# A change to a kernel

A Trainium2 kernel in raw Bass. Each change is traced through the code before it is run; then its result is given, and at the end why.

## The inputs

From the reference program:

~~~python
kernel_name = 'mk_gnn_preln_d1_gnn_r8_6ca9d3'
_drawn_inputs = setup_inputs
def setup_inputs(seed: int=0):
    np.random.seed(seed)
    _w = jnp.asarray
    def _rec_inputs():
        import jax
        import jax.numpy as jnp
        _gk = jax.random.key(seed)
        x = -0.000202 + 1 * jax.random.normal(jax.random.fold_in(_gk, 1), (12500, 64), jnp.float32)
        src = jax.random.randint(jax.random.fold_in(_gk, 2), (200000,), 0, 12500, jnp.int32)
        dst = jnp.minimum((12500 * jax.random.uniform(jax.random.fold_in(_gk, 3), (200000,)) ** 2.0).astype(jnp.int32), 99999)
        _o = jnp.argsort(dst, stable=True)
        src = src[_o]
        dst = dst[_o]
        edge_attr_32 = 0.000196303 + 1.00016 * jax.random.normal(jax.random.fold_in(_gk, 11), (200000, 32), jnp.float32)
        return (x, src, dst, edge_attr_32)
    x, src, dst, edge_attr_32 = _rec_inputs()
    def _L0_gnn_setup():
        import jax, jax.numpy as jnp
        import numpy as np
        N, D, E, ED, L = (12500, 64, 100000, 32, 5)
        LN_EPS = 1e-05
        def _leaky(x):
            return jax.nn.leaky_relu(x, negative_slope=0.1)
        key = jax.random.key(seed)
        ks = jax.random.split(key, 16)
        s = 0.05
        return {'x': jax.random.normal(ks[0], (N, D), dtype=jnp.float32), 'edge_index': jax.random.randint(ks[1], (2, E), 0, N, dtype=jnp.int64), 'edge_attr': jax.random.normal(ks[2], (E, ED), dtype=jnp.float32), 'W1': jax.random.normal(ks[3], (L, D, 2 * D), dtype=jnp.float32) * s, 'b1': jnp.zeros((L, 2 * D), dtype=jnp.float32), 'W2': jax.random.normal(ks[4], (L, 2 * D, D), dtype=jnp.float32) * s, 'b2': jnp.zeros((L, D), dtype=jnp.float32), 'We1': jax.random.normal(ks[5], (L, ED, D), dtype=jnp.float32) * s, 'be1': jnp.zeros((L, D), dtype=jnp.float32), 'We2': jax.random.normal(ks[6], (L, D, D), dtype=jnp.float32) * s, 'be2': jnp.zeros((L, D), dtype=jnp.float32), 'res_w': jnp.ones((L,), dtype=jnp.float32), 'dot_scale': jnp.ones((L,), dtype=jnp.float32), 'ln_g': jnp.ones((L, D), dtype=jnp.float32), 'ln_b': jnp.zeros((L, D), dtype=jnp.float32)}
    _L0_gnn_all = _L0_gnn_setup()
    _L0_gnn_in = {k: v for k, v in _L0_gnn_all.items() if k in ('W1', 'b1', 'W2', 'b2', 'We1', 'be1', 'We2', 'be2', 'res_w', 'dot_scale', 'ln_g', 'ln_b')}
    del _L0_gnn_all
    return {'x': x, 'src': src, 'dst': dst, 'edge_attr_32': edge_attr_32, 'L0_gnn_W1': _L0_gnn_in['W1'], 'L0_gnn_b1': _L0_gnn_in['b1'], 'L0_gnn_W2': _L0_gnn_in['W2'], 'L0_gnn_b2': _L0_gnn_in['b2'], 'L0_gnn_We1': _L0_gnn_in['We1'], 'L0_gnn_be1': _L0_gnn_in['be1'], 'L0_gnn_We2': _L0_gnn_in['We2'], 'L0_gnn_be2': _L0_gnn_in['be2'], 'L0_gnn_res_w': _L0_gnn_in['res_w'], 'L0_gnn_dot_scale': _L0_gnn_in['dot_scale'], 'L0_gnn_ln_g': _L0_gnn_in['ln_g'], 'L0_gnn_ln_b': _L0_gnn_in['ln_b']}
def setup_inputs(seed=0):
    import zlib
    import numpy as np
    out = dict(_drawn_inputs(seed))
    spreads = {'L0_gnn_b1': (0.0, 0.1),
     'L0_gnn_b2': (0.0, 0.1),
     'L0_gnn_be1': (0.0, 0.1),
     'L0_gnn_be2': (0.0, 0.1),
     'L0_gnn_res_w': (1.0, 0.2),
     'L0_gnn_dot_scale': (1.0, 0.2),
     'L0_gnn_ln_g': (1.0, 0.2),
     'L0_gnn_ln_b': (0.0, 0.1)}
    factors = {}
    for name, (base, spread) in spreads.items():
        noise = np.random.default_rng([zlib.crc32(name.encode()), seed]).standard_normal(out[name].shape)
        drawn = base * np.exp(spread * noise) if base else spread * noise
        out[name] = jnp.asarray(drawn.astype(out[name].dtype))
    for name, factor in factors.items():
        out[name] = (out[name] * factor).astype(out[name].dtype)
    return out
~~~

## The kernel

This version passes the check below. Parts that the changes do not touch are left out, as marked.

~~~python
from contextlib import ExitStack
import concourse.bass as bass
from concourse import mybir
F32 = mybir.dt.float32
I32 = mybir.dt.int32
ALU = mybir.AluOpType
ACT = mybir.ActivationFunctionType
P = 128
TILE = 128
HALF = 512
GROUP = 1024
TPG = GROUP // TILE
TPH = HALF // TILE
RING = 4
WIN = 128
SUB = 4
TN = 448
ROWS = TN // SUB
SLOPE = 0.1
EPS = 1e-5
def sizes(n_nodes, n_edges):
    tiles = -(-n_nodes // (2 * TN))
    tiles += tiles % 2
    tiles = max(tiles, 4)
    groups = -(-n_edges // (GROUP * RING)) * RING
    return tiles, 2 * TN * tiles, groups
def build(nc, a, N, D, E, ED, L):
    NT, NPAD, NG = sizes(N, E)
    NHALF = NPAD // 2
    NPAIR = NT // 2
    IT = NG // RING
    H = 2 * D
    FW = NPAD // TN
    NC = NG * TPG
# ... lines 35 to 39 left out
    h_rows = [nc.dram_tensor(f"h_rows{p}", (NPAD, D), F32, kind="Internal").ap() for p in range(2)]
    with ExitStack() as ctx:
        def sb(name, shape, dt=F32):
            return ctx.enter_context(nc.sbuf_tensor(name, shape, dt))
        def bank(name):
            return ctx.enter_context(nc.psum_tensor(name, [P, 512], F32))
        def sem(name):
            return ctx.enter_context(nc.semaphore(name))
        state = sb("state", [D, NPAD + WIN])
        x_packed = sb("x_packed", [P, NHALF])
# ... lines 50 to 55 left out
        center = sb("center", [D, 3 * D])
        center_both = sb("center_both", [P, P])
        spread = sb("spread", [P, P])
# ... lines 59 to 66 left out
        eps = sb("eps", [P, 1])
        warm = sb("warm", [P, 1])
        far_sum = sb("far_sum", [P, 1])
        node_w = sb("node_w", [P, H + 2 * D + 1])
        ln_w = sb("ln_w", [P, 2])
        edge_w = sb("edge_w", [P, 2 * P + D + 3])
        scale = sb("scale", [P, 1])
# ... lines 74 to 88 left out
        square = sb("square", [P, 2, TN])
        std = sb("std", [P, TN])
        rstd = sb("rstd", [P, TN])
        normed = sb("normed", [P, TN])
        y_sum = sb("y_sum", [P, 2, TN])
        y_act = sb("y_act", [P, 2, TN])
        h_out = sb("h_out", [ROWS, 2 * SUB * D])
        final = sb("final", [P, TN])
        banks = [bank(f"bank{i}") for i in range(8)]
        cent_ps = e_ps = banks[0:2]
        y_ps = hid_ps = banks[2:4]
        h_ps = banks[4:6]
        var_ps = far_ps = banks[6]
        win_ps = [banks[7], banks[4]]
        tile_ps = [banks[5], banks[6]]
        x_head_landed, start_landed, dst_landed = sem("x_head_landed"), sem("start_landed"), sem("dst_landed")
        planned, plan_product, plan_ready = sem("planned"), sem("plan_product"), sem("plan_ready")
        filled, consts_ready, column_ready, eps_ready, table_ready = (
            sem("filled"), sem("consts_ready"), sem("column_ready"), sem("eps_ready"), sem("table_ready"))
        prep, counted, totalled, flag_ready = sem("prep"), sem("counted"), sem("totalled"), sem("flag_ready")
        node_w_landed, ln_landed, edge_w_landed = sem("node_w_landed"), sem("ln_landed"), sem("edge_w_landed")
# ... lines 110 to 123 left out
        cent_ready, square_ready, var_ready, std_ready, rstd_ready, norm_ready, low_ready, high_ready = (
            sem("cent_ready"), sem("square_ready"), sem("var_ready"), sem("std_ready"),
            sem("rstd_ready"), sem("norm_ready"), sem("low_ready"), sem("high_ready"))
        y_biased = sem("y_biased")
        y_ready, y_acted, h_ready, h_biased = sem("y_ready"), sem("y_acted"), sem("h_ready"), sem("h_biased")
        h_stored = sem("h_stored")
        affine_ready, final_ready = sem("affine_ready"), sem("final_ready")
        packed_moved = sem("packed_moved")
        passed = {e: sem(f"passed_{e}") for e in ("sp", "pool", "pe", "dve")}
        block = ctx.enter_context(nc.Block())
        ds = bass.ds
        assert 2 * NC + 2 * NG <= TPG * TN
        far_pick_flat = far_pick[:, :, :].rearrange("p t w -> p (t w)")
        def scratch(n):
            return far_pick_flat[:, n * NC:(n + 1) * NC]
        def own_wait(eng, name):
            eng.sem_inc(passed[name], 1)
        def low(t):
            return state[:, ds(t * 2 * TN, TN)]
        def high(t):
            return state[:, ds(t * 2 * TN + TN, TN)]
        def one(table, n):
            return table[ds(n, 1)].rearrange("a p c -> (a p) c")
        def rounds(eng, first, edges):
            first()
            with eng.Fori(0, L - 1) as l:
                edges(l, False)
            edges(L - 1, True)
        def rounds_by_parity(eng, first, edges):
            first()
            pairs = (L - 1) // 2
            if pairs:
                with eng.Fori(0, pairs) as p:
                    for parity in range(2):
                        edges(2 * p + parity, False, parity)
            for l in range(2 * pairs, L):
                edges(l, l == L - 1, l % 2)
        def node_tiles(eng, step):
            def peeled(t):
                step(t, t % 2, t + 2 < NT, 0 <= t + 1 < NT, 0 <= t < NT, t > 0)
            for t in range(-2, 2):
                peeled(t)
            if NPAIR > 2:
                with eng.Fori(1, NPAIR - 1) as i:
                    for j in range(2):
                        step(2 * i + j, j, True, True, True, True)
            for t in range(NT - 2, NT + 1):
                peeled(t)
        def edge_groups(eng, group):
            def iteration(i, afters):
                go = eng.value_load(tile_go[0:1, ds(i, 1)], min_val=0, max_val=1)
                t = eng.value_load(tile_at[0:1, ds(i, 1)], min_val=0, max_val=NT - 1)
                def step(body):
                    with eng.If(go > 0):
                        body(t)
                for u in range(RING):
                    group(i, u, afters[u], step)
            with eng.Fori(0, IT - 1) as i:
                iteration(i, [2] * RING)
            iteration(IT - 1, [min(2, RING - 1 - u) for u in range(RING)])
        def other_tiles(eng, body):
            begin = eng.value_load(tiles_in_loop[0:1, 0:1], min_val=0, max_val=NT - 1)
            with eng.Fori(begin, NT) as t:
                body(t)
        def if_far(eng, body):
            count = eng.value_load(far_count[0:1, 0:1], min_val=0, max_val=NG * GROUP)
            with eng.If(count > 0):
                body()
        @block.sync
        def _(sp):
# ... lines 194 to 205 left out
            def load(g, u):
                sp.dma_start(src[:, u, :], one(a["src_tiles"], g)).then_inc(src_landed[u], 16)
                sp.dma_start(attr[:, u, :], one(a["attr_t"], g)).then_inc(attr_landed[u], 16)
            for u in range(RING):
                load(u, u)
            def store_h(k, t, parity):
                sp.wait_ge(h_biased, k * NT + t + 1)
                for side in range(2):
                    to = h_rows[parity][ds(t * 2 * TN + side * TN, TN), :]
                    sp.dma_start(to.rearrange("(p s) f -> p (s f)", s=SUB),
                                 h_out[:, side * SUB * D:(side + 1) * SUB * D]).then_inc(h_stored, 16)
            def store_y(t):
                sp.wait_ge(final_ready, t + 1)
                sp.dma_start(a["y"][:, ds(t * TN, TN)], final[:, :]).then_inc(packed_moved, 16)
            def first():
                store_h(0, 0, 0)
                with sp.Fori(1, NT) as t:
                    store_h(0, t, 0)
                sp.wait_ge(plan_ready, 2)
            def far_pass(l):
                with sp.Fori(0, NG) as g:
                    sp.wait_ge(far_added, (l * NG + g) * FW + 1)
                    sp.dma_start(far_src[:, :], one(a["src_tiles"], g)).then_inc(far_src_landed, 16)
                    sp.dma_start(far_attr[:, :], one(a["attr_t"], g)).then_inc(far_attr_landed, 16)
                sp.wait_ge(far_added, (l + 1) * NG * FW + 1)
                own_wait(sp, "sp")
            def edges(l, last, parity):
                sp.dma_start(ln_w[:, :], one(a["ln_pack"], l)).then_inc(ln_landed, 16)
                if not last:
                    sp.dma_start(node_w[:, :], one(a["node_pack"], l + 1)).then_inc(node_w_landed, 16)
                def store(t):
                    if last:
                        store_y(t)
                    else:
                        store_h(l + 1, t, 1 - parity)
                def group(i, u, after, step):
                    if after == 2 and not (isinstance(i, int) and i == IT - 1):
                        sp.wait_ge(msg_ready, l * NG + i * RING + u + 1)
                        load(i * RING + RING + u, u)
                    elif not last:
                        sp.wait_ge(msg_ready, l * NG + i * RING + u + 1)
                        load(u, u)
                    if u == RING - 1:
                        step(store)
                edge_groups(sp, group)
                if not last:
                    sp.wait_ge(added, 2 * NG * (l + 1) + 1)
                    own_wait(sp, "sp")
                if_far(sp, lambda: far_pass(l))
                if not last:
                    sp.dma_start(edge_w[:, :], one(a["edge_pack"], l + 1)).then_inc(edge_w_landed, 16)
                other_tiles(sp, store)
            rounds_by_parity(sp, first, edges)
            sp.wait_ge(packed_moved, 32 + 16 * NT)
        @block.gpsimd
        def _(pool):
            pool.iota(column_i[:, :], pattern=[[1, TN]], base=0, channel_multiplier=0).then_inc(column_ready, 1)
            pool.iota(part_i[:, :], pattern=[[0, 1]], base=0, channel_multiplier=1).then_inc(column_ready, 1)
            pool.wait_ge(filled, 11)
            pool.affine_select(out=center_both[:, :], in_=center_both[:, :], compare_op=ALU.not_equal,
                               fill=1.0 - 1.0 / D, base=0, pattern=[[-1, P]], channel_multiplier=1
                               ).then_inc(consts_ready, 1)
            for c in (0, 2):
                part = center[:, c * D:(c + 1) * D]
                pool.affine_select(out=part, in_=part, compare_op=ALU.not_equal, fill=1.0 - 1.0 / D,
                                   base=0, pattern=[[-1, D]], channel_multiplier=1).then_inc(consts_ready, 1)
            def gathers(table, index, to, landed, tiles=TPG):
                for j in range(TPH):
                    for side in range(2):
                        t, at = side * TPH + j, (2 * j + side) * D
                        if t >= tiles:
                            continue
                        pool.indirect_dma_start(
                            to[:, at:at + D], None, table,
                            bass.IndirectOffsetOnAxis(ap=index[:, t:t + 1], axis=0)).then_inc(landed(t), 16)
            def far_pass(l, table):
                with pool.Fori(0, NG) as g:
                    pool.wait_ge(far_src_landed, 16 * (l * NG + g + 1))
                    own_wait(pool, "pool")
                    gathers(table, far_src, far_rows, lambda t: far_rows_landed[t % 4])
            def edges(l, last, parity):
                table = h_rows[parity]
                pool.wait_ge(h_stored, 32 * NT * (l + 1))
                own_wait(pool, "pool")
                def group(i, u, tiles):
                    pool.wait_ge(src_landed[u], 16 * (l * IT + i + 1))
                    own_wait(pool, "pool")
                    gathers(table, src[:, u, :], rows[:, u, :], lambda t: rows_landed[u], tiles)
                with pool.Fori(0, IT - 1) as i:
                    for u in range(RING):
                        group(i, u, TPG)
                for u in range(RING):
                    group(IT - 1, u, last_tiles[u])
                pool.wait_ge(plan_ready, 2)
                own_wait(pool, "pool")
                if_far(pool, lambda: far_pass(l, table))
            rounds_by_parity(pool, lambda: None, edges)
        @block.tensor
        def _(pe):
            def centered(t, to):
                pe.matmul(to[:, 0:TN], center[:, 0:P], low(t), start=True, stop=False)
                pe.matmul(to[:, 0:TN], center[:, D:3 * D], high(t), start=False, stop=True
                          ).then_inc(cent_ready, 1)
            def variance(q, j, to):
                pe.wait_ge(square_ready, q + 1)
                pe.matmul(to[:, 0:TN], spread[:, :], square[:, j, :], start=True, stop=True
                          ).then_inc(var_ready, 1)
            def y(q, t, to):
                pe.wait_ge(low_ready, q + 1)
                own_wait(pe, "pe")
                pe.matmul(to[0][:, 0:TN], node_w[0:D, 0:H], low(t), start=True, stop=True).then_inc(y_ready, 1)
                pe.wait_ge(high_ready, q + 1)
                own_wait(pe, "pe")
                pe.matmul(to[1][:, 0:TN], node_w[0:D, 0:H], high(t), start=True, stop=True).then_inc(y_ready, 1)
            def h(q, to):
                for side in range(2):
                    pe.wait_ge(y_acted, 2 * q + side + 1)
                    for s in range(SUB):
                        at = (side * SUB + s) * D
                        mm = pe.matmul(to[0:ROWS, at:at + D], y_act[:, side, s:TN:SUB],
                                       node_w[:, H:H + D], start=True, stop=True)
                mm.then_inc(h_ready, 1)
            def first():
                pe.wait_ge(consts_ready, 3)
                pe.wait_ge(x_head_landed, 32)
                pe.wait_ge(node_w_landed, 16)
                def step(t, j, head, norm, mlp, rows):
                    begun = not (isinstance(t, int) and t < 0)
                    if norm:
                        if begun:
                            pe.wait_ge(std_ready, t + 1)
                        variance(t + 1, 1 - j, var_ps)
                    if rows:
                        h(t - 1, h_ps[1 - j])
                    if head:
                        if begun:
                            pe.wait_ge(norm_ready, t + 1)
                            own_wait(pe, "pe")
                        if isinstance(t, int) and t == 0:
                            pe.wait_ge(packed_moved, 32)
                        pe.matmul(cent_ps[j][:, 0:TN], center_both[:, :], x_packed[:, ds((t + 2) * TN, TN)],
                                  start=True, stop=True).then_inc(cent_ready, 1)
                    if mlp:
                        y(t, t, y_ps)
                node_tiles(pe, step)
                pe.wait_ge(counted, 1)
                pe.matmul(win_ps[0][0:NT, 0:1], ones[:, :], far_sum[:, :], start=True, stop=True
                          ).then_inc(totalled, 1)
                pe.wait_ge(planned, 1)
                pe.matmul(win_ps[1][0:NT, 0:NT], ones[0:NT, :], plan[:, 2, 0:NT], start=True, stop=True
                          ).then_inc(plan_product, 1)
                pe.wait_ge(planned, 2)
                pe.matmul(tile_ps[0][0:1, 0:IT], due[:, 4:5], plan[:, 0, 0:IT], start=True, stop=True
                          ).then_inc(plan_product, 1)
                pe.wait_ge(plan_ready, 2)
            def edge_hidden(attributes, v):
                return pe.matmul(hid_ps[v][:, :], edge_w[0:2 * ED, 0:P], attributes, start=True, stop=True)
# ... lines 363 to 367 left out
            def far_pass(l):
                with pe.Fori(0, NG) as g:
                    n = l * NG + g
                    pe.wait_ge(far_attr_landed, 16 * (n + 1))
                    edge_hidden(far_attr[:, :], 0).then_inc(far_hid_ready, 1)
                    pe.wait_ge(far_hid_acted, n + 1)
                    edge_out(0).then_inc(far_e_ready, 1)
                    with pe.Fori(0, FW) as w:
                        pe.wait_ge(far_picked, n * FW + w + 1)
                        for t in range(TPG):
                            at = (2 * (t % TPH) + t // TPH) * D
                            mm = pe.matmul(far_ps[0:D, 0:TN], msg[:, at:at + D], far_pick[:, t, :],
                                           start=(t == 0), stop=(t == TPG - 1))
                        mm.then_inc(far_win_ready, 1)
                pe.wait_ge(far_added, (l + 1) * NG * FW + 1)
                own_wait(pe, "pe")
            def edges(l, last):
                pe.wait_ge(edge_w_landed, 16 * (l + 1))
                pe.wait_ge(w2s_ready, 2 * (l + 1))
                pe.wait_ge(h_biased, (l + 1) * NT)
                own_wait(pe, "pe")
                def hidden_of(u, use):
                    pe.wait_ge(attr_landed[u], 16 * (l * IT + use + 1))
                    edge_hidden(attr[:, u, :], u % 2).then_inc(hid_ready, 1)
# ... lines 392 to 397 left out
                def group(i, u, after, step):
                    n, v = l * NG + i * RING + u, u % 2
                    if u == 0:
                        step(lambda t: tile_centered(t, 2 * n + 1))
                    if u == 1:
                        step(tile_variance)
                    if after > 1:
                        hidden_of((u + 2) % RING, i + (u + 2) // RING)
                    if after > 0:
                        out_of(n + 1, 1 - v)
                    pe.wait_ge(msg_ready, n + 1)
                    for side in range(2):
                        for j in range(TPH):
                            at = (2 * j + side) * D
                            mm = pe.matmul(win_ps[side][0:D, 0:WIN], msg[:, at:at + D],
                                           pick[:, v, side * TPH + j, :], start=(j == 0), stop=(j == TPH - 1))
                        mm.then_inc(win_ready, 1)
                    if u == 2 and not last:
                        step(tile_y)
                    if u == 3 and not last:
                        step(tile_h)
                k = l + 1
                cent, var = tile_ps
                def tile_centered(t, sums):
                    pe.wait_ge(added, sums)
                    if last:
                        pe.wait_ge(norm_ready, k * NT + t)
                    else:
                        pe.wait_ge(h_biased, k * NT + t)
                    own_wait(pe, "pe")
                    centered(t, cent)
                def tile_variance(t):
                    variance(k * NT + t, 0, var)
                def tile_y(t):
                    pe.wait_ge(node_w_landed, 16 * (k + 1))
                    y(k * NT + t, t, [var, cent])
                def tile_h(t):
                    h(k * NT + t, var)
# ... lines 436 to 438 left out
                if_far(pe, lambda: far_pass(l))
                def tile(t):
                    tile_centered(t, 2 * NG * (l + 1) + 1)
                    tile_variance(t)
                    if not last:
                        tile_y(t)
                        tile_h(t)
                other_tiles(pe, tile)
            rounds(pe, first, edges)
        @block.scalar
        def _(act):
            act.wait_ge(eps_ready, 1)
            act.activation(warm[:, :], eps[:, :], ACT.Sqrt).then_inc(table_ready, 1)
            def squared(q, j, of):
                act.wait_ge(cent_ready, q + 1)
                act.activation(square[:, j, :], of[:, 0:TN], ACT.Square).then_inc(square_ready, 1)
            def root(q, of):
                act.wait_ge(var_ready, q + 1)
                act.activation(std[:, :], of[:, 0:TN], ACT.Sqrt, bias=eps[:, :]).then_inc(std_ready, 1)
            def biased(q, of):
                for side in range(2):
                    act.wait_ge(y_ready, 2 * q + side + 1)
                    act.activation(y_sum[:, side, :], of[side][:, 0:TN], ACT.Identity,
                                   bias=node_w[:, H + 2 * D:H + 2 * D + 1]).then_inc(y_biased, 1)
            def first():
                def positive(t):
                    act.wait_ge(norm_ready, t + 1)
                    act.activation(high(t), normed[D:P, :], ACT.Relu).then_inc(high_ready, 1)
                def step(t, j, head, norm, mlp, rows):
                    if norm:
                        root(t + 1, var_ps)
                    if head:
                        squared(t + 2, j, cent_ps[j])
                    if mlp:
                        biased(t, y_ps)
                    if norm:
                        positive(t + 1)
                node_tiles(act, step)
                act.wait_ge(plan_ready, 2)
# ... lines 478 to 480 left out
            def far_pass(l):
                with act.Fori(0, NG) as g:
                    act.wait_ge(far_hid_ready, l * NG + g + 1)
                    hidden_biased(0).then_inc(far_hid_biased, 1)
            def edges(l, last):
                k = l + 1
                cent, var = tile_ps
                def edge_hidden(n, v):
                    act.wait_ge(hid_ready, n + 1)
                    hidden_biased(v).then_inc(hid_biased, 1)
                def tile_squared(t):
                    squared(k * NT + t, 0, cent)
                def tile_root(t):
                    root(k * NT + t, var)
                def tile_affine(t):
                    act.wait_ge(ln_landed, 16 * k)
                    if last:
                        act.wait_ge(packed_moved, 32 + 16 * t)
                    act.wait_ge(norm_ready, k * NT + t + 1)
                    if last:
                        act.activation(final[:, :], normed[:, :], ACT.Identity, scale=ln_w[:, 0:1],
                                       bias=ln_w[:, 1:2]).then_inc(affine_ready, 1)
                    else:
                        act.activation(high(t), normed[D:P, :], ACT.Identity, scale=ln_w[D:P, 0:1],
                                       bias=ln_w[D:P, 1:2]).then_inc(high_ready, 1)
                def tile_biased(t):
                    biased(k * NT + t, [var, cent])
                def group(i, u, after, step):
                    if u < 3:
                        step([tile_squared, tile_root, tile_affine][u])
                    elif not last:
                        step(tile_biased)
                    if after > 1:
                        edge_hidden(l * NG + i * RING + u + 2, u % 2)
                edge_hidden(l * NG, 0)
                edge_hidden(l * NG + 1, 1)
                edge_groups(act, group)
                if_far(act, lambda: far_pass(l))
                def tile(t):
                    tile_squared(t)
                    tile_root(t)
                    tile_affine(t)
                    if not last:
                        tile_biased(t)
                other_tiles(act, tile)
            rounds(act, first, edges)
        @block.vector
        def _(dve):
            dve.memset(eps[:, :], EPS).then_inc(eps_ready, 1)
            dve.memset(state[:, NPAD:NPAD + WIN], 0.0).then_inc(added, 1)
            dve.memset(ones[:, :], 1.0).then_inc(far_added, 1)
            dve.memset(center[:, D:2 * D], 0.0).then_inc(filled, 1)
# ... lines 533 to 564 left out
            def plan_tiles():
# ... lines 566 to 593 left out
                dve.reduce_max(tiles_in_loop[:, :], turn, axis=mybir.AxisListType.X).then_inc(plan_ready, 1)
            def leaky(out, y):
                return dve.scalar_tensor_tensor(out, y, SLOPE, y, ALU.mult, ALU.max)
            def normalize(q, of):
                dve.wait_ge(std_ready, q + 1)
                dve.reciprocal(rstd[:, :], std[:, :]).then_inc(rstd_ready, 1)
                dve.wait_ge(rstd_ready, q + 1)
                dve.tensor_tensor(normed[:, :], of[:, 0:TN], rstd[:, :], ALU.mult).then_inc(norm_ready, 1)
            def y_leaky(q):
                for side in range(2):
                    dve.wait_ge(y_biased, 2 * q + side + 1)
                    leaky(y_act[:, side, :], y_sum[:, side, :]).then_inc(y_acted, 1)
            def h_sum(q, of, stored):
                dve.wait_ge(h_ready, q + 1)
                if stored is not None:
                    dve.wait_ge(h_stored, stored)
                dve.tensor_tensor(h_out[:, :].rearrange("p (s f) -> p s f", f=D),
                                  of[0:ROWS, :].rearrange("p (s f) -> p s f", f=D),
                                  node_w[0:ROWS, H + D:H + 2 * D].unsqueeze(1).to_broadcast((ROWS, 2 * SUB, D)),
                                  ALU.add).then_inc(h_biased, 1)
            def first():
                def norm(t, j):
                    normalize(t, cent_ps[j])
                    dve.wait_ge(norm_ready, t + 1)
                    dve.tensor_single_scalar(low(t), normed[0:D, :], 0.0, ALU.max).then_inc(low_ready, 1)
                def step(t, j, head, norm_part, mlp, rows):
                    if norm_part:
                        norm(t + 1, 1 - j)
                    if rows:
                        h_sum(t - 1, h_ps[1 - j], None if isinstance(t, int) and t == 1 else 32 * (t - 1))
                    if mlp:
                        y_leaky(t)
                node_tiles(dve, step)
                place_edges()
                plan_tiles()
                dve.wait_ge(plan_ready, 2)
# ... lines 630 to 660 left out
            def edges(l, last):
# ... lines 662 to 710 left out
                        step(tile_h)
                k = l + 1
                cent, var = tile_ps
                def tile_norm(t):
                    q = k * NT + t
                    normalize(q, cent)
                    if not last:
                        dve.wait_ge(ln_landed, 16 * k)
                        dve.wait_ge(norm_ready, q + 1)
                        dve.tensor_scalar(low(t), normed[0:D, :], ln_w[0:D, 0:1], ln_w[0:D, 1:2],
                                          ALU.mult, ALU.add).then_inc(low_ready, 1)
                def tile_final(t):
                    dve.wait_ge(affine_ready, t + 1)
                    dve.tensor_tensor(final[:, :], final[:, :], x_packed[:, ds(t * TN, TN)],
                                      ALU.add).then_inc(final_ready, 1)
                def tile_leaky(t):
                    y_leaky(k * NT + t)
                def tile_h(t):
                    h_sum(k * NT + t, var, 32 * (k * NT + t))
# ... lines 730 to 735 left out
                    else:
                        tile_leaky(t)
                        tile_h(t)
                other_tiles(dve, tile)
            dve.wait_ge(column_ready, 4)
            rounds(dve, first, edges)
    return nc
def kernel(x, src, dst, edge_attr_32, L0_gnn_W1, L0_gnn_b1, L0_gnn_W2, L0_gnn_b2, L0_gnn_We1, L0_gnn_be1,
# ... lines 744 to 751 left out
    (N, D), (E, ED), L = x.shape, attr.shape, W1.shape[0]
    NT, NPAD, NG = sizes(N, E)
# ... lines 754 to 761 left out
    def on_rows(v):
        return np.broadcast_to(v[:, None, :], (L, P, v.shape[1]))
    def down(v):
        return np.concatenate([v, v], 1)[:, :, None]
# ... lines 766 to 779 left out
    aps = {n: nc.dram_tensor(n, v.shape, mybir.dt.from_np(v.dtype), kind="ExternalInput").ap()
           for n, v in arrays.items()}
    aps["y"] = nc.dram_tensor("y", (P, NPAD // 2), F32, kind="ExternalOutput").ap()
# ... lines 783 to 786 left out
~~~

## The check

Each version is built for the chip and then run in the instruction-level simulator with its race detector on. The run must end, and the outputs must be finite and agree with the reference within bounds. A version can fail by a data race, a semaphore race, a deadlock, NaN or inf, wrong values, a read of memory that it has not written, or a refusal by the build. The simulator fills memory that was never written with NaN and refuses most reads of bytes that still belong to an earlier tile.

## Change 1, to the kernel above

~~~diff
--- before.py
+++ after.py
@@ -16,6 +16,8 @@
 SUB = 4
 TN = 448
 ROWS = TN // SUB
+PIECE = TN // 2
+PROWS = PIECE // SUB
 SLOPE = 0.1
 EPS = 1e-5
 def sizes(n_nodes, n_edges):
@@ -93,6 +95,7 @@
         y_sum = sb("y_sum", [P, 2, TN])
         y_act = sb("y_act", [P, 2, TN])
         h_out = sb("h_out", [ROWS, 2 * SUB * D])
+        piece_rows = sb("piece_rows", [PROWS, 2, 2 * SUB * D])
         final = sb("final", [P, TN])
         banks = [bank(f"bank{i}") for i in range(8)]
         cent_ps = e_ps = banks[0:2]
@@ -101,6 +104,7 @@
         var_ps = far_ps = banks[6]
         win_ps = [banks[7], banks[4]]
         tile_ps = [banks[5], banks[6]]
+        piece_ps = [[banks[c], banks[2 + c], banks[(4, 7)[c]], banks[(5, 6)[c]]] for c in range(2)]
         x_head_landed, start_landed, dst_landed = sem("x_head_landed"), sem("start_landed"), sem("dst_landed")
         planned, plan_product, plan_ready = sem("planned"), sem("plan_product"), sem("plan_ready")
         filled, consts_ready, column_ready, eps_ready, table_ready = (
@@ -138,10 +142,18 @@
             return far_pick_flat[:, n * NC:(n + 1) * NC]
         def own_wait(eng, name):
             eng.sem_inc(passed[name], 1)
-        def low(t):
-            return state[:, ds(t * 2 * TN, TN)]
-        def high(t):
-            return state[:, ds(t * 2 * TN + TN, TN)]
+        def columns(c):
+            return slice(0, TN) if c is None else slice(c * PIECE, (c + 1) * PIECE)
+        def upto(q, c=None):
+            return 2 * (q + 1) if c is None else 2 * q + c + 1
+        def upto_side(q, side, c=None):
+            return 4 * q + 2 * (side + 1) if c is None else 4 * q + 2 * c + side + 1
+        def counts(c):
+            return 2 if c is None else 1
+        def low(t, c=None):
+            return state[:, ds(t * 2 * TN + columns(c).start, columns(c).stop - columns(c).start)]
+        def high(t, c=None):
+            return state[:, ds(t * 2 * TN + TN + columns(c).start, columns(c).stop - columns(c).start)]
         def one(table, n):
             return table[ds(n, 1)].rearrange("a p c -> (a p) c")
         def rounds(eng, first, edges):
@@ -181,10 +193,12 @@
             with eng.Fori(0, IT - 1) as i:
                 iteration(i, [2] * RING)
             iteration(IT - 1, [min(2, RING - 1 - u) for u in range(RING)])
-        def other_tiles(eng, body):
+        def other_tiles(eng, body, pieces):
             begin = eng.value_load(tiles_in_loop[0:1, 0:1], min_val=0, max_val=NT - 1)
-            with eng.Fori(begin, NT) as t:
-                body(t)
+            with eng.If(begin < NT - 1):
+                with eng.Fori(begin, NT - 1) as t:
+                    body(t)
+            pieces()
         def if_far(eng, body):
             count = eng.value_load(far_count[0:1, 0:1], min_val=0, max_val=NG * GROUP)
             with eng.If(count > 0):
@@ -209,14 +223,23 @@
             for u in range(RING):
                 load(u, u)
             def store_h(k, t, parity):
-                sp.wait_ge(h_biased, k * NT + t + 1)
+                sp.wait_ge(h_biased, upto(k * NT + t))
                 for side in range(2):
                     to = h_rows[parity][ds(t * 2 * TN + side * TN, TN), :]
                     sp.dma_start(to.rearrange("(p s) f -> p (s f)", s=SUB),
                                  h_out[:, side * SUB * D:(side + 1) * SUB * D]).then_inc(h_stored, 16)
-            def store_y(t):
-                sp.wait_ge(final_ready, t + 1)
-                sp.dma_start(a["y"][:, ds(t * TN, TN)], final[:, :]).then_inc(packed_moved, 16)
+            def store_h_piece(k, c, parity):
+                sp.wait_ge(h_biased, upto(k * NT + NT - 1, c))
+                at = (NT - 1) * 2 * TN
+                to = h_rows[parity][at:at + 2 * TN, :].rearrange("(side p s) f -> p side (s f)", side=2, s=SUB)
+                sp.dma_start(to[c * PROWS:(c + 1) * PROWS],
+                             piece_rows[:, c, :].rearrange("p (side f) -> p side f", side=2)
+                             ).then_inc(h_stored, 16)
+            def store_y(t, c=None):
+                sp.wait_ge(final_ready, upto(t, c))
+                at, width = columns(c).start, columns(c).stop - columns(c).start
+                sp.dma_start(a["y"][:, ds(t * TN + at, width)], final[:, columns(c)]
+                             ).then_inc(packed_moved, 16)
             def first():
                 store_h(0, 0, 0)
                 with sp.Fori(1, NT) as t:
@@ -254,9 +277,15 @@
                 if_far(sp, lambda: far_pass(l))
                 if not last:
                     sp.dma_start(edge_w[:, :], one(a["edge_pack"], l + 1)).then_inc(edge_w_landed, 16)
-                other_tiles(sp, store)
+                def pieces():
+                    for c in range(2):
+                        if last:
+                            store_y(NT - 1, c)
+                        else:
+                            store_h_piece(l + 1, c, 1 - parity)
+                other_tiles(sp, store, pieces)
             rounds_by_parity(sp, first, edges)
-            sp.wait_ge(packed_moved, 32 + 16 * NT)
+            sp.wait_ge(packed_moved, 32 + 16 * (NT + 1))
         @block.gpsimd
         def _(pool):
             pool.iota(column_i[:, :], pattern=[[1, TN]], base=0, channel_multiplier=0).then_inc(column_ready, 1)
@@ -302,29 +331,30 @@
             rounds_by_parity(pool, lambda: None, edges)
         @block.tensor
         def _(pe):
-            def centered(t, to):
-                pe.matmul(to[:, 0:TN], center[:, 0:P], low(t), start=True, stop=False)
-                pe.matmul(to[:, 0:TN], center[:, D:3 * D], high(t), start=False, stop=True
-                          ).then_inc(cent_ready, 1)
-            def variance(q, j, to):
-                pe.wait_ge(square_ready, q + 1)
-                pe.matmul(to[:, 0:TN], spread[:, :], square[:, j, :], start=True, stop=True
-                          ).then_inc(var_ready, 1)
-            def y(q, t, to):
-                pe.wait_ge(low_ready, q + 1)
-                own_wait(pe, "pe")
-                pe.matmul(to[0][:, 0:TN], node_w[0:D, 0:H], low(t), start=True, stop=True).then_inc(y_ready, 1)
-                pe.wait_ge(high_ready, q + 1)
-                own_wait(pe, "pe")
-                pe.matmul(to[1][:, 0:TN], node_w[0:D, 0:H], high(t), start=True, stop=True).then_inc(y_ready, 1)
-            def h(q, to):
+            def centered(t, to, c=None):
+                to = to[:, columns(c)]
+                pe.matmul(to, center[:, 0:P], low(t, c), start=True, stop=False)
+                pe.matmul(to, center[:, D:3 * D], high(t, c), start=False, stop=True
+                          ).then_inc(cent_ready, counts(c))
+            def variance(q, j, to, c=None):
+                pe.wait_ge(square_ready, upto(q, c))
+                pe.matmul(to[:, columns(c)], spread[:, :], square[:, j, columns(c)], start=True, stop=True
+                          ).then_inc(var_ready, counts(c))
+            def y(q, t, to, c=None):
+                for side, nodes, ready in ((0, low, low_ready), (1, high, high_ready)):
+                    pe.wait_ge(ready, upto(q, c))
+                    own_wait(pe, "pe")
+                    pe.matmul(to[side][:, columns(c)], node_w[0:D, 0:H], nodes(t, c), start=True, stop=True
+                              ).then_inc(y_ready, counts(c))
+            def h(q, to, c=None):
+                begin, end = columns(c).start, columns(c).stop
                 for side in range(2):
-                    pe.wait_ge(y_acted, 2 * q + side + 1)
+                    pe.wait_ge(y_acted, upto_side(q, side, c))
                     for s in range(SUB):
                         at = (side * SUB + s) * D
-                        mm = pe.matmul(to[0:ROWS, at:at + D], y_act[:, side, s:TN:SUB],
+                        mm = pe.matmul(to[0:(end - begin) // SUB, at:at + D], y_act[:, side, begin + s:end:SUB],
                                        node_w[:, H:H + D], start=True, stop=True)
-                mm.then_inc(h_ready, 1)
+                mm.then_inc(h_ready, counts(c))
             def first():
                 pe.wait_ge(consts_ready, 3)
                 pe.wait_ge(x_head_landed, 32)
@@ -333,13 +363,15 @@
                     begun = not (isinstance(t, int) and t < 0)
                     if norm:
                         if begun:
-                            pe.wait_ge(std_ready, t + 1)
+                            pe.wait_ge(std_ready, upto(t))
                         variance(t + 1, 1 - j, var_ps)
                     if rows:
+                        if not (isinstance(t, int) and t == 1):
+                            pe.wait_ge(h_biased, upto(t - 2))
                         h(t - 1, h_ps[1 - j])
                     if head:
                         if begun:
-                            pe.wait_ge(norm_ready, t + 1)
+                            pe.wait_ge(norm_ready, upto(t))
                             own_wait(pe, "pe")
                         if isinstance(t, int) and t == 0:
                             pe.wait_ge(packed_moved, 32)
@@ -384,7 +416,7 @@
             def edges(l, last):
                 pe.wait_ge(edge_w_landed, 16 * (l + 1))
                 pe.wait_ge(w2s_ready, 2 * (l + 1))
-                pe.wait_ge(h_biased, (l + 1) * NT)
+                pe.wait_ge(h_biased, 2 * (l + 1) * NT)
                 own_wait(pe, "pe")
                 def hidden_of(u, use):
                     pe.wait_ge(attr_landed[u], 16 * (l * IT + use + 1))
@@ -421,9 +453,9 @@
                 def tile_centered(t, sums):
                     pe.wait_ge(added, sums)
                     if last:
-                        pe.wait_ge(norm_ready, k * NT + t)
+                        pe.wait_ge(norm_ready, upto(k * NT + t - 1))
                     else:
-                        pe.wait_ge(h_biased, k * NT + t)
+                        pe.wait_ge(h_biased, upto(k * NT + t - 1))
                     own_wait(pe, "pe")
                     centered(t, cent)
                 def tile_variance(t):
@@ -443,27 +475,41 @@
                     if not last:
                         tile_y(t)
                         tile_h(t)
-                other_tiles(pe, tile)
+                def pieces():
+                    q = k * NT + NT - 1
+                    for c in range(2):
+                        centered(NT - 1, piece_ps[c][0], c)
+                    for c in range(2):
+                        variance(q, 1, piece_ps[c][1], c)
+                    if not last:
+                        pe.wait_ge(node_w_landed, 16 * (k + 1))
+                        for c in range(2):
+                            y(q, NT - 1, piece_ps[c][2:4], c)
+                        for c in range(2):
+                            h(q, piece_ps[c][1], c)
+                other_tiles(pe, tile, pieces)
             rounds(pe, first, edges)
         @block.scalar
         def _(act):
             act.wait_ge(eps_ready, 1)
             act.activation(warm[:, :], eps[:, :], ACT.Sqrt).then_inc(table_ready, 1)
-            def squared(q, j, of):
-                act.wait_ge(cent_ready, q + 1)
-                act.activation(square[:, j, :], of[:, 0:TN], ACT.Square).then_inc(square_ready, 1)
-            def root(q, of):
-                act.wait_ge(var_ready, q + 1)
-                act.activation(std[:, :], of[:, 0:TN], ACT.Sqrt, bias=eps[:, :]).then_inc(std_ready, 1)
-            def biased(q, of):
+            def squared(q, j, of, c=None):
+                act.wait_ge(cent_ready, upto(q, c))
+                act.activation(square[:, j, columns(c)], of[:, columns(c)], ACT.Square
+                               ).then_inc(square_ready, counts(c))
+            def root(q, of, c=None):
+                act.wait_ge(var_ready, upto(q, c))
+                act.activation(std[:, columns(c)], of[:, columns(c)], ACT.Sqrt, bias=eps[:, :]
+                               ).then_inc(std_ready, counts(c))
+            def biased(q, of, c=None):
                 for side in range(2):
-                    act.wait_ge(y_ready, 2 * q + side + 1)
-                    act.activation(y_sum[:, side, :], of[side][:, 0:TN], ACT.Identity,
-                                   bias=node_w[:, H + 2 * D:H + 2 * D + 1]).then_inc(y_biased, 1)
+                    act.wait_ge(y_ready, upto_side(q, side, c))
+                    act.activation(y_sum[:, side, columns(c)], of[side][:, columns(c)], ACT.Identity,
+                                   bias=node_w[:, H + 2 * D:H + 2 * D + 1]).then_inc(y_biased, counts(c))
             def first():
                 def positive(t):
-                    act.wait_ge(norm_ready, t + 1)
-                    act.activation(high(t), normed[D:P, :], ACT.Relu).then_inc(high_ready, 1)
+                    act.wait_ge(norm_ready, upto(t))
+                    act.activation(high(t), normed[D:P, :], ACT.Relu).then_inc(high_ready, 2)
                 def step(t, j, head, norm, mlp, rows):
                     if norm:
                         root(t + 1, var_ps)
@@ -492,17 +538,17 @@
                     squared(k * NT + t, 0, cent)
                 def tile_root(t):
                     root(k * NT + t, var)
-                def tile_affine(t):
+                def tile_affine(t, c=None):
                     act.wait_ge(ln_landed, 16 * k)
                     if last:
                         act.wait_ge(packed_moved, 32 + 16 * t)
-                    act.wait_ge(norm_ready, k * NT + t + 1)
+                    act.wait_ge(norm_ready, upto(k * NT + t, c))
                     if last:
-                        act.activation(final[:, :], normed[:, :], ACT.Identity, scale=ln_w[:, 0:1],
-                                       bias=ln_w[:, 1:2]).then_inc(affine_ready, 1)
+                        act.activation(final[:, columns(c)], normed[:, columns(c)], ACT.Identity,
+                                       scale=ln_w[:, 0:1], bias=ln_w[:, 1:2]).then_inc(affine_ready, counts(c))
                     else:
-                        act.activation(high(t), normed[D:P, :], ACT.Identity, scale=ln_w[D:P, 0:1],
-                                       bias=ln_w[D:P, 1:2]).then_inc(high_ready, 1)
+                        act.activation(high(t, c), normed[D:P, columns(c)], ACT.Identity, scale=ln_w[D:P, 0:1],
+                                       bias=ln_w[D:P, 1:2]).then_inc(high_ready, counts(c))
                 def tile_biased(t):
                     biased(k * NT + t, [var, cent])
                 def group(i, u, after, step):
@@ -522,7 +568,18 @@
                     tile_affine(t)
                     if not last:
                         tile_biased(t)
-                other_tiles(act, tile)
+                def pieces():
+                    q = k * NT + NT - 1
+                    for c in range(2):
+                        squared(q, 1, piece_ps[c][0], c)
+                    for c in range(2):
+                        root(q, piece_ps[c][1], c)
+                    for c in range(2):
+                        tile_affine(NT - 1, c)
+                    if not last:
+                        for c in range(2):
+                            biased(q, piece_ps[c][2:4], c)
+                other_tiles(act, tile, pieces)
             rounds(act, first, edges)
         @block.vector
         def _(dve):
@@ -594,28 +651,35 @@
                 dve.reduce_max(tiles_in_loop[:, :], turn, axis=mybir.AxisListType.X).then_inc(plan_ready, 1)
             def leaky(out, y):
                 return dve.scalar_tensor_tensor(out, y, SLOPE, y, ALU.mult, ALU.max)
-            def normalize(q, of):
-                dve.wait_ge(std_ready, q + 1)
-                dve.reciprocal(rstd[:, :], std[:, :]).then_inc(rstd_ready, 1)
-                dve.wait_ge(rstd_ready, q + 1)
-                dve.tensor_tensor(normed[:, :], of[:, 0:TN], rstd[:, :], ALU.mult).then_inc(norm_ready, 1)
-            def y_leaky(q):
+            def normalize(q, of, c=None):
+                at = columns(c)
+                dve.wait_ge(std_ready, upto(q, c))
+                dve.reciprocal(rstd[:, at], std[:, at]).then_inc(rstd_ready, counts(c))
+                dve.wait_ge(rstd_ready, upto(q, c))
+                dve.tensor_tensor(normed[:, at], of[:, at], rstd[:, at], ALU.mult).then_inc(norm_ready, counts(c))
+            def y_leaky(q, c=None):
                 for side in range(2):
-                    dve.wait_ge(y_biased, 2 * q + side + 1)
-                    leaky(y_act[:, side, :], y_sum[:, side, :]).then_inc(y_acted, 1)
+                    dve.wait_ge(y_biased, upto_side(q, side, c))
+                    leaky(y_act[:, side, columns(c)], y_sum[:, side, columns(c)]).then_inc(y_acted, counts(c))
+            def h_sum_piece(q, of, c):
+                dve.wait_ge(h_ready, upto(q, c))
+                dve.tensor_tensor(piece_rows[:, c, :].rearrange("p (s f) -> p s f", f=D),
+                                  of[0:PROWS, :].rearrange("p (s f) -> p s f", f=D),
+                                  node_w[0:PROWS, H + D:H + 2 * D].unsqueeze(1).to_broadcast((PROWS, 2 * SUB, D)),
+                                  ALU.add).then_inc(h_biased, 1)
             def h_sum(q, of, stored):
-                dve.wait_ge(h_ready, q + 1)
+                dve.wait_ge(h_ready, upto(q))
                 if stored is not None:
                     dve.wait_ge(h_stored, stored)
                 dve.tensor_tensor(h_out[:, :].rearrange("p (s f) -> p s f", f=D),
                                   of[0:ROWS, :].rearrange("p (s f) -> p s f", f=D),
                                   node_w[0:ROWS, H + D:H + 2 * D].unsqueeze(1).to_broadcast((ROWS, 2 * SUB, D)),
-                                  ALU.add).then_inc(h_biased, 1)
+                                  ALU.add).then_inc(h_biased, 2)
             def first():
                 def norm(t, j):
                     normalize(t, cent_ps[j])
-                    dve.wait_ge(norm_ready, t + 1)
-                    dve.tensor_single_scalar(low(t), normed[0:D, :], 0.0, ALU.max).then_inc(low_ready, 1)
+                    dve.wait_ge(norm_ready, upto(t))
+                    dve.tensor_single_scalar(low(t), normed[0:D, :], 0.0, ALU.max).then_inc(low_ready, 2)
                 def step(t, j, head, norm_part, mlp, rows):
                     if norm_part:
                         norm(t + 1, 1 - j)
@@ -711,18 +775,20 @@
                         step(tile_h)
                 k = l + 1
                 cent, var = tile_ps
-                def tile_norm(t):
+                def tile_norm(t, c=None, of=cent):
                     q = k * NT + t
-                    normalize(q, cent)
+                    normalize(q, of, c)
                     if not last:
                         dve.wait_ge(ln_landed, 16 * k)
-                        dve.wait_ge(norm_ready, q + 1)
-                        dve.tensor_scalar(low(t), normed[0:D, :], ln_w[0:D, 0:1], ln_w[0:D, 1:2],
-                                          ALU.mult, ALU.add).then_inc(low_ready, 1)
-                def tile_final(t):
-                    dve.wait_ge(affine_ready, t + 1)
-                    dve.tensor_tensor(final[:, :], final[:, :], x_packed[:, ds(t * TN, TN)],
-                                      ALU.add).then_inc(final_ready, 1)
+                        dve.wait_ge(norm_ready, upto(q, c))
+                        dve.tensor_scalar(low(t, c), normed[0:D, columns(c)], ln_w[0:D, 0:1], ln_w[0:D, 1:2],
+                                          ALU.mult, ALU.add).then_inc(low_ready, counts(c))
+                def tile_final(t, c=None):
+                    at, width = columns(c).start, columns(c).stop - columns(c).start
+                    dve.wait_ge(affine_ready, upto(t, c))
+                    dve.tensor_tensor(final[:, columns(c)], final[:, columns(c)],
+                                      x_packed[:, ds(t * TN + at, width)],
+                                      ALU.add).then_inc(final_ready, counts(c))
                 def tile_leaky(t):
                     y_leaky(k * NT + t)
                 def tile_h(t):
@@ -736,7 +802,20 @@
                     else:
                         tile_leaky(t)
                         tile_h(t)
-                other_tiles(dve, tile)
+                def pieces():
+                    q = k * NT + NT - 1
+                    for c in range(2):
+                        tile_norm(NT - 1, c, piece_ps[c][0])
+                    for c in range(2):
+                        if last:
+                            tile_final(NT - 1, c)
+                        else:
+                            y_leaky(q, c)
+                    if not last:
+                        dve.wait_ge(h_stored, 32 * (NT * k))
+                        for c in range(2):
+                            h_sum_piece(q, piece_ps[c][1], c)
+                other_tiles(dve, tile, pieces)
             dve.wait_ge(column_ready, 4)
             rounds(dve, first, edges)
     return nc
~~~

### Trace

1. Hunks in the diff's order.
- Constants: PIECE = 224, PROWS = 56.
- Buffers: `piece_rows` [56, 2, 512] fp32; `piece_ps[0]` = banks 0, 2, 4, 5; `piece_ps[1]` = banks 1, 3, 7, 6.
- Helpers: `columns`, `upto`, `upto_side`, `counts`; `low` and `high` take a piece.
- `other_tiles`: loops `begin` to NT-1 under an `If`, then calls `pieces()`.
- Sync: `store_h` and `store_y` use doubled counts; `store_h_piece` is new; the final wait becomes 32 + 16*(NT+1).
- Tensor helpers: `centered`, `variance`, `y`, `h` take a piece and increment by `counts(c)`.
- Tensor `first`: waits on `std_ready` and `norm_ready` are rescaled, and a new `h_biased` wait precedes `h`.
- Tensor `edges`: rescaled waits, new `pieces`.
- Scalar: `squared`, `root`, `biased`, `positive`, `tile_affine` rescaled; new `pieces` with square slot 1.
- Vector: `normalize`, `y_leaky`, `h_sum`, `norm`, `tile_norm`, `tile_final` rescaled; new `h_sum_piece` and `pieces`.

2. Sizes. 12500/896 rounds up to 14, so NT = 14 and NPAD = 12544. 200000/4096 rounds up to 49, so NG = 196 and IT = 49. A whole tile is now worth 2 on each rescaled semaphore, and a piece 1. `y_ready`, `y_biased` and `y_acted` are worth 4 a tile.

3. `piece_rows` indexing. In `h`, piece c takes `y_act[:, side, begin + s:end:SUB]`, which is 56 columns, node column c*224 + 4p + s. The destination splits rows as `"(side p s) f -> p side (s f)"` and takes `to[c * PROWS:(c + 1) * PROWS]`, so row side*448 + 4(c*56+p) + s. These agree. The PSUM output [0:56, 512] fills one 2 KiB bank. The growth is 4 KiB a partition; no total can be formed, since many buffers are left out.

4. `h_stored` totals. A round with pieces gives 13*32 + 2*16 = 448 = 32*NT, which matches the pool wait `32 * NT * (l + 1)`. `packed_moved` ends at 32 + 13*16 + 32 = 32 + 16*15, which matches the final wait.

5. Are the banks of the pieces free? Banks 0 to 3 belong to the edge work, whose last user is behind `msg_ready` on the tensor queue. Bank 6 was last read by `h_sum` of the preceding tile; piece `y` waits on `low_ready`, incremented on the vector queue after that. Afterwards `pe.wait_ge(h_biased, 2 * (l + 1) * NT)` guards the next round's writes to banks 2 and 3. `std` is covered because `tile_affine` of the earlier tile waits on `norm_ready` before the scalar queue reaches the piece's `root`.

6. Does `pieces` on the tensor engine read `state` before the last sums? It calls `centered` with no `added` wait, where `tile` had `2 * NG * (l + 1) + 1`. When `begin` is 13 the loop adds no wait either. Lines 436 to 438, just before `if_far`, are left out, so nothing printed settles this point.

7. Now each rescaled semaphore is matched against every printed producer, starting with `cent_ready`. Its waiter is `act.wait_ge(cent_ready, upto(q, c))`, hence 2(q+1) for a whole tile. `centered` increments by `counts(c)` = 2. But `first` does not call `centered`. Its `step` issues the matmul of `center_both` with `x_packed` directly, ending in `start=True, stop=True).then_inc(cent_ready, 1)`. The diff's hunk there covers lines from `begun = ...` to the `packed_moved` wait and stops before this matmul; no later hunk reaches it. The increment remains 1.

8. Run `node_tiles` by hand in `first`.
- Tensor, t = -2: norm is 0 <= -1, false; rows false; head is true. The matmul for tile 0 raises `cent_ready` to 1. mlp false.
- Scalar, t = -2: norm false; head calls `squared(0, 0, cent_ps[0])`, which waits for `cent_ready` >= upto(0) = 2. The value is 1.
- Tensor, t = -1: norm is 0 <= 0, true; `begun` is false, so no `std_ready` wait; `variance(0, 0, var_ps)` waits for `square_ready` >= 2.
- `square_ready` is raised only by `squared`, whose first call is blocked.
- The second head matmul, which would raise `cent_ready` to 2, follows `variance(0)` in the same `step` body: the order is `if norm`, `if rows`, `if head`.

9. Could anything else release it? The tensor queue's wait on `square_ready` holds back the later head matmul: the Trainium skill says matrix multiplies start and complete in program order, and only weight loads are pulled ahead, so no reordering saves it. The other printed `cent_ready` producer, `centered`, is called only in `edges`, after `first`. The vector queue waits at `norm(0)` for `std_ready` >= 2, from `root(0)`, which follows the blocked `squared(0)`; it raises nothing useful. Sync waits for `h_biased` >= 2, and the pool for `h_stored`. The cycle is tensor on `square_ready`, scalar on `cent_ready`.

10. In the old code the same trace had `squared(0)` waiting for 1, met by the t = -2 matmul, so the loop advanced. The mismatch comes wholly from the doubled wait.

11. Remaining producers in `first`. `positive` gives `high_ready` 2 and `norm` gives `low_ready` 2; `variance` gives 2, `y` 2 a side, `h` 2, `h_sum` 2. All match. The added `pe.wait_ge(h_biased, upto(t - 2))` refers to a vector step that needs only the previous tensor step, so it adds no cycle. `cent_ready` alone was missed.

12. Weighing. The stall occurs at the first two trips of the first loop, on every schedule and before any round of edges, so it precedes whatever step 6 might hold. No wrong value can be output, because the run cannot end. The forecast is a deadlock between the tensor and scalar engines.

Verdict before the run: it deadlocks (chance of passing: 2 in 100).

### Result

The version deadlocked.

~~~text
DeadlockException: Deadlock detected!
simulate(): machine quiescent with 5 timeline(s) still parked — deadlock:
  Core 0: ACT waits for PE, PE waits for ACT.
  The program has branches, so an instruction said to be still to come may never run.
  Core 0: ACT is stuck at I-3088 (EventSemaphore, just before kernel.py:498): cent_ready (Sem155) is 1 and must be >= 2. PE I-1801 (Matmult, kernel.py:378) would add 1, but comes 2 instructions after I-1799, where PE is stuck; 14 more instructions would add to it.
  Core 0: PE is stuck at I-1799 (EventSemaphore, just before kernel.py:341): square_ready (Sem156) is 0 and must be >= 2. ACT I-3089 (Activation, kernel.py:498) would add 2, but comes 1 instruction after I-3088, where ACT is stuck; 15 more instructions would add to it.
  Core 0: DVE is stuck at I-3828 (EventSemaphore, just before kernel.py:657): std_ready (Sem158) is 0 and must be >= 2. ACT I-3091 (Activation, kernel.py:502) would add 2, but comes 3 instructions after I-3088, where ACT is stuck; 15 more instructions would add to it.
  Core 0: PL is stuck at I-987 (EventSemaphore): h_stored (Sem168) is 0 and must be >= 448. SP I-69 (DMACopy, kernel.py:229) would add 16, but SP is stuck at it; 19 more instructions would add to it.
  Core 0: SP is stuck at I-69 (DMACopy, kernel.py:229): h_biased (Sem167) is 0 and must be >= 2. DVE I-3851 (TensorTensor, kernel.py:674) would add 2, but comes 23 instructions after I-3828, where DVE is stuck; 10 more instructions would add to it.
~~~

## Trying a fix

Steps 7 and 8 found this: ACT needs `cent_ready` 2 and has 1; PE I-1801, adding 1, stands behind I-1799's wait on `square_ready`. The `center_both` matmul must add 2. Step 6's open question gets its `added` wait in the tensor `pieces`, as `tile` has.

~~~diff
--- before.py
+++ after.py
@@ -377,5 +377,5 @@
                             pe.wait_ge(packed_moved, 32)
                         pe.matmul(cent_ps[j][:, 0:TN], center_both[:, :], x_packed[:, ds((t + 2) * TN, TN)],
-                                  start=True, stop=True).then_inc(cent_ready, 1)
+                                  start=True, stop=True).then_inc(cent_ready, 2)
                     if mlp:
                         y(t, t, y_ps)
@@ -478,4 +478,6 @@
                 def pieces():
                     q = k * NT + NT - 1
+                    pe.wait_ge(added, 2 * NG * (l + 1) + 1)
+                    own_wait(pe, "pe")
                     for c in range(2):
                         centered(NT - 1, piece_ps[c][0], c)
~~~

Fourteen head matmuls now bring `cent_ready` to 28, which is `upto(13)`, so `squared` and every later round count from the right base. The `added` wait uses the count that `tile` already reaches and cannot form a cycle. What remains is a stale count in a left-out line, most likely in the vector code, or an SBUF total. The printed counts and bank reuse agree, so a pass is likelier than not. Chance of passing: 85 in 100.

The patched version passed the check.

The pass confirms that the doubled increment removes the stall; the patched version was not run on a chip. The increment cures the fault and keeps the whole change. The `added` wait with its `own_wait` was not tested alone, so its need is not proven: it guesses at lines 436 to 438, and is extra order if they already wait. It would then give up no printed overlap. No other printed increment needs mending.

## Why change 1 failed

A semaphore has one unit. Once `squared` waits for `upto(q, c)`, every instruction that raises `cent_ready` for a whole tile has to add 2, whether it stands inside `centered` or, like the matmul of `center_both`, outside it.

The rule comes from the code. The Trainium skill's hang guide names unsatisfiable semaphore waits as a cause of hangs, so a chip would hang as well; not run there. Before the change the same increment of 1 was matched by a wait for `q + 1`.

The trace in hindsight. Steps 7 and 8 decided it: the increment left at 1, then the hand run of t = -2 and t = -1. Step 9's parked waits for DVE, SP and the pool queue also match the message.

Step 5 is too broad where far edges exist: the far pass then uses bank 2 (`hid_ps[0]`) after the last `msg_ready` wait. "Bank 6 was last read by `h_sum` of the preceding tile" holds for the rounds in which piece `y` runs. Step 11 is false in "needs only the previous tensor step": `h_sum` also waits on `h_stored`, so on the sync queue's earlier stores, though the patched version shows that the added `h_biased` wait makes no cycle.

Step 6 rested on left-out lines. The patched version puts an `added` wait into the tensor `pieces`, so its pass does not tell whether the version without that wait would have raced. The doubt played no part in the deadlock, which comes before any round of edges.

To carry over. When a change rescales what one unit of work adds to a semaphore, list every instruction that increments it, including those written outside the rescaled helper, and run the first trips with the new counts.
